# A change to a kernel

A Trainium2 kernel in raw Bass. Each change is traced through the code before it is run; then its result is given, and at the end why.

## The inputs

From the reference program:

~~~python
kernel_name = 'mk_rec_standalone_d1_rec_r8_cf6735'
_drawn_inputs = setup_inputs
def setup_inputs(seed: int=0):
    np.random.seed(seed)
    _w = jnp.asarray
    def _rec_inputs():
        import jax
        import jax.numpy as jnp
        _rk = jax.random.key(seed)
        r_sparse_embed = -0.000928989 + 1.00043 * jax.random.normal(jax.random.fold_in(_rk, 1), (512, 32, 16), jnp.float32)
        return r_sparse_embed
    r_sparse_embed = _rec_inputs()
    def _L0_rec_setup():
        import jax, jax.numpy as jnp
        import numpy as np
        NUM_FIELD = 32
        EMBED_DIM = 16
        BATCH = 256
        def _cin(x0, conv_params, split_flags):
            B, _, D = x0.shape
            x = x0
            results = []
            for (W, b), split in zip(conv_params, split_flags):
                h = x.shape[1]
                z = jnp.einsum('bhd,bmd->bhmd', x, x0).reshape(B, h * x0.shape[1], D)
                xk = jax.nn.relu(jnp.einsum('oc,bcd->bod', W, z) + b[None, :, None])
                if split:
                    half = xk.shape[1] // 2
                    x, xk = (xk[:, :half], xk[:, half:])
                else:
                    x = xk
                results.append(xk)
            return jnp.sum(jnp.concatenate(results, axis=1), axis=2)
        key = jax.random.key(seed)
        ks = jax.random.split(key, 6)
        def xavier(k, shape):
            fan_in, fan_out = (shape[1], shape[0])
            lim = np.sqrt(6.0 / (fan_in + fan_out))
            return jax.random.uniform(k, shape, jnp.float32, -lim, lim)
        sparse_embed = jax.random.normal(ks[0], (BATCH, NUM_FIELD, EMBED_DIM), jnp.float32)
        W1 = xavier(ks[1], (128, NUM_FIELD * 32))
        W2 = xavier(ks[2], (128, NUM_FIELD * 64))
        W3 = xavier(ks[3], (128, NUM_FIELD * 64))
        Wo = jax.random.normal(ks[4], (1, 256), jnp.float32) * np.sqrt(2.0 / (256 + 1))
        return {'sparse_embed': sparse_embed, 'W1': W1, 'b1': jnp.zeros((128,), jnp.float32), 'W2': W2, 'b2': jnp.zeros((128,), jnp.float32), 'W3': W3, 'b3': jnp.zeros((128,), jnp.float32), 'Wo': Wo, 'bo': jnp.zeros((1,), jnp.float32)}
    _L0_rec_all = _L0_rec_setup()
    _L0_rec_in = {k: v for k, v in _L0_rec_all.items() if k in ('W1', 'b1', 'W2', 'b2', 'W3', 'b3', 'Wo', 'bo')}
    del _L0_rec_all
    return {'r_sparse_embed': r_sparse_embed, 'L0_rec_W1': _L0_rec_in['W1'], 'L0_rec_b1': _L0_rec_in['b1'], 'L0_rec_W2': _L0_rec_in['W2'], 'L0_rec_b2': _L0_rec_in['b2'], 'L0_rec_W3': _L0_rec_in['W3'], 'L0_rec_b3': _L0_rec_in['b3'], 'L0_rec_Wo': _L0_rec_in['Wo'], 'L0_rec_bo': _L0_rec_in['bo']}
def setup_inputs(seed=0):
    import zlib
    import numpy as np
    out = dict(_drawn_inputs(seed))
    spreads = {'L0_rec_b1': (0.0, 0.1), 'L0_rec_b2': (0.0, 0.1), 'L0_rec_b3': (0.0, 0.1)}
    factors = {}
    for name, (base, spread) in spreads.items():
        noise = np.random.default_rng([zlib.crc32(name.encode()), seed]).standard_normal(out[name].shape)
        drawn = base * np.exp(spread * noise) if base else spread * noise
        out[name] = jnp.asarray(drawn.astype(out[name].dtype))
    for name, factor in factors.items():
        out[name] = (out[name] * factor).astype(out[name].dtype)
    return out
~~~

## The kernel

This version passes the check below. Parts that the changes do not touch are left out, as marked.

~~~python
from contextlib import ExitStack
import concourse.bass as bass
from concourse import mybir
F32 = mybir.dt.float32
F32R = mybir.dt.float32r
ALU = mybir.AluOpType
ACT = mybir.ActivationFunctionType
AX_X = mybir.AxisListType.X
P = 128
Q = 32
D = 16
BATCH = 512
N = BATCH * D
CH = 512
NCHUNK = N // CH
SAMPLES = CH // D
EARLY = BATCH - SAMPLES
HALF = 64
X_HALF = {1: slice(0, HALF), 2: slice(HALF, P)}
RESULTS = {1: slice(HALF, P), 2: slice(0, HALF), 3: slice(0, P)}
GT = 4
RING = 3
SPLIT = {1: (2,), 2: (3, 3, 3, 3), 3: (3, 3, 3, 3)}
BY_DVE = {1: (1,), 2: (1, 0, 1, 0), 3: (1, 0, 1, 0)}
ZX_BANK = {0: 1, 1: 0, 3: 1, 5: 0, 7: 1}
X_TILE = {1: 2, 2: 3, 3: 3}
POOL_TILE = {1: 3, 2: 1, 3: 1}
QUARTER = {1: 1, 2: 0, 3: 0}
ROWS = 2 * Q
PARTS = 3
ZT = 4
GROUPS = {layer: len(s) for layer, s in SPLIT.items()}
PER_ITER = sum(GROUPS.values())
DVE_PER_ITER = sum(n for by_dve in BY_DVE.values() for n in by_dve)
FIRST = {1: 0, 2: GROUPS[1], 3: GROUPS[1] + GROUPS[2]}
NATIVE_GROUPS = 3
NATIVE_CUT = 2
BSLOTS = 3
XSLOTS = 2
NAT1 = GT - SPLIT[1][0]
XT = GT + 2
XQ = GT
XREP = GT + 1
LOOP = (4, NCHUNK - 2)
LAYERS = {1: (2, 1, 3), 2: (3, 1, 2)}
W_PARTS = {1: (0,), 2: (1, 0), 3: (0, 1)}
def tile_places(layer):
    native = [(g, t) for g, s in enumerate(SPLIT[layer]) for t in range(GT - s)]
    split = [(g, t) for g, s in enumerate(SPLIT[layer]) for t in range(GT - s, GT)]
    return native, split
def split_part(layer, part):
    if layer == 1:
        return slice(0, sum(SPLIT[1]))
    middle = sum(SPLIT[layer][:GROUPS[layer] // 2])
    return (slice(0, middle), slice(middle, sum(SPLIT[layer])))[part]
def layers_of(i):
    return [layer for layer in in_order(i) if exists(i - layer + 1)]
def in_order(i):
    return LAYERS.get(i, (1, 2, 3)) if isinstance(i, int) else (1, 2, 3)
def positions(i):
    return [FIRST[layer] + g for layer in in_order(i) for g in range(GROUPS[layer])]
def groups_before(i):
    if isinstance(i, int) and (i < 2 or i > NCHUNK):
        return sum(GROUPS[layer] for k in range(i) for layer in layers_of(k))
    return i * PER_ITER + (sum(GROUPS[layer] for k in range(2) for layer in layers_of(k)) - 2 * PER_ITER)
def dve_tiles_before(i):
    if isinstance(i, int) and (i < 2 or i > NCHUNK):
        return sum(by_dve for k in range(i) for *_, by_dve in dve_tiles(k))
    return i * DVE_PER_ITER + (sum(by_dve for k in range(2) for *_, by_dve in dve_tiles(k)) - 2 * DVE_PER_ITER)
def dve_tiles(i):
    order = [(layer, g) for layer in layers_of(i) for g in range(GROUPS[layer])]
    return [(layer, g, 0 if is_native(groups_before(i) + k) else BY_DVE[layer][g])
            for k, (layer, g) in enumerate(order)]
def groups_through(layer, c):
    i = c + layer - 1
    if isinstance(i, int):
        here = layers_of(i)
        return groups_before(i) + sum(GROUPS[k] for k in here[:here.index(layer) + 1])
    return groups_before(i) + FIRST[layer] + GROUPS[layer]
def is_native(q):
    return isinstance(q, int) and q < NATIVE_GROUPS
def i_is(i, number):
    return isinstance(i, int) and i == number
def exists(chunk):
    return not isinstance(chunk, int) or 0 <= chunk < NCHUNK
def steps(i):
    found, q, e = [], groups_before(i), dve_tiles_before(i)
    for layer, g, by_dve in dve_tiles(i):
        found.append((FIRST[layer] + g, layer, g, q + len(found), e))
        e = e + by_dve
    return found
def parts_of(layer, g):
    by_dve = BY_DVE[layer][g]
    return GT - SPLIT[layer][g], GT + QUARTER[layer] - by_dve, by_dve
def slot_of(i, k):
    return (groups_before(i) + k) % RING if isinstance(i, int) else k % RING
assert groups_before(2) % RING == 0 and PER_ITER % RING == 0
def iterate(engine, body, last):
    for i in range(LOOP[0]):
        body(i)
    with engine.Fori(LOOP[0], LOOP[1]) as i:
        body(i)
    for i in range(LOOP[1], last + 1):
        body(i)
def cin_kernel(nc, xt, w1, w2, w3, cols, bo, out):
    with ExitStack() as ctx:
        def sb(name, shape, dt=F32):
            return ctx.enter_context(nc.sbuf_tensor(name, shape, dt))
        def sem(name):
            return ctx.enter_context(nc.semaphore(name))
# ... lines 111 to 119 left out
        cols_sb = sb("cols_sb", [P, 5])
        bo_sb = sb("bo_sb", [1, 1])
# ... lines 122 to 126 left out
        x_out = {layer: sb(f"x{layer}_sb", [P, CH]) for layer in (1, 2)}
        results12 = sb("results12", [P, CH])
        results3 = sb("results3", [P, CH])
        a_rep = {2: sb("a2_rep", [P, 2, CH]), 3: sb("a3_rep", [P, 2, CH])}
        z_fifth = results3
        pooled12 = sb("pooled12", [P, BATCH + SAMPLES])
        pooled3 = sb("pooled3", [P, BATCH])
        terms = sb("terms", [P, EARLY])
        ones = sb("ones", [P, 1])
        out_sb = sb("out_sb", [1, BATCH])
        def psum(name, shape):
            return ctx.enter_context(nc.psum_tensor(name, shape, F32))
        x_ps = psum("x_ps", [P, CH])
        a_ps = psum("a_ps", [P, 2, CH])
        zx_ps = psum("zx_ps", [P, 2, CH])
        y_ps = {layer: psum(f"y{layer}_ps", [P, CH]) for layer in (1, 2, 3)}
# ... lines 143 to 147 left out
        bo_loaded = sem("bo_loaded")
        w1_summed = sem("w1_summed")
        w1_rest_summed = sem("w1_rest_summed")
        w_rounded = {layer: sem(f"w{layer}_rounded") for layer in (1, 2, 3)}
        w_split = {layer: sem(f"w{layer}_split") for layer in (1, 2, 3)}
        wq_rounded = sem("wq_rounded")
        wq_made = sem("wq_made")
        x0_loaded = sem("x0_loaded")
        x_loaded = sem("x_loaded")
        b0_loaded = (sem("b0_loaded"), sem("b0_rest_loaded"))
        b_loaded = sem("b_loaded")
        x_in_psum = sem("x_in_psum")
        a_spread = {2: (sem("a2_0_spread"), sem("a2_1_spread")),
                    3: (sem("a3_0_spread"), sem("a3_1_spread"))}
        a_in_psum = {2: (sem("a2_0_in_psum"), sem("a2_1_in_psum")),
                     3: (sem("a3_0_in_psum"), sem("a3_1_in_psum"))}
        z_native_ready = sem("z_native_ready")
# ... lines 165 to 171 left out
        group_used = sem("group_used")
        x_ready = {layer: sem(f"x{layer}_ready") for layer in (1, 2)}
        results_ready = {layer: sem(f"results{layer}_ready") for layer in (1, 2, 3)}
        pooled12_done = sem("pooled12_done")
        pooled3_done = sem("pooled3_done")
        ones_set = sem("ones_set")
        terms_made = sem("terms_made")
        last_begun = sem("last_begun")
        out_summed = sem("out_summed")
        out_ready = sem("out_ready")
        out_stored = sem("out_stored")
        LAST = (NCHUNK - 1) * ROWS * CH
        X_DMAS, B_DMAS, A_DMAS = 8, 4, (2, 3)
        def bank(layer, c):
            return y_ps[2] if layer == 3 and i_is(c, NCHUNK - 1) else y_ps[layer]
        block = ctx.enter_context(nc.Block())
        @block.sync
        def _(sp):
            def rows_of(c, first, partitions, tiles):
                run = bass.AP(xt.tensor, first * CH, partitions + tiles[:-1] + [[1, LAST + tiles[-1][1]]])
                n = bass.ds(c * (ROWS * CH), tiles[-1][1])
                return run[:, n] if len(tiles) == 1 else run[:, :, n]
            def load_x(c):
                if not isinstance(c, int) or c > 1:
                    sp.wait_ge(x_loaded, (c - 1) * (16 * X_DMAS))
                place = (c % XSLOTS) * (XT * CH)
                loaded = x0_loaded if i_is(c, 0) else x_loaded
                for r in range(P // Q):
                    rows = slice(Q * r, Q * r + Q)
                    sp.dma_start(shifted[rows, bass.ds(place, GT * CH)],
                                 rows_of(c, GT * r, [[CH, Q]], [[1, GT * CH]])).then_inc(loaded, 16)
                    sp.dma_start(shifted[rows, bass.ds(place + XQ * CH, 2 * CH)].rearrange("p (t n) -> p t n", t=2),
                                 rows_of(c, Q // 2, [[CH, Q]], [[Q // 2 * CH, 2], [1, CH]])).then_inc(loaded, 16)
            def load_b(c, parts=None):
                if not isinstance(c, int) or c > 1:
                    sp.wait_ge(b_loaded, (c - 1) * (16 * B_DMAS))
                if not isinstance(c, int) or c >= BSLOTS:
                    sp.wait_ge(z_native_ready, groups_before(c))
                for j, end, loaded in parts or ((0, 8, b_loaded),):
                    size = (end - j) * CH
                    dst = b_fac[:, bass.ds((c % BSLOTS) * (8 * CH) + j * CH, size)]
                    for m in range(4):
                        sp.dma_start(dst[Q * m:Q * m + Q], rows_of(c, 8 * m + j, [[0, Q]], [[1, size]])
                                     ).then_inc(loaded, 16)
            def spread(layer, c):
                sp.wait_ge(x_ready[layer], c + 1)
                top = X_HALF[layer].start
                for k, to, rows, count in ((0, 0, 0, 2), (0, 2, 0, 2), (1, 1, 0, 2), (1, 3, 0, 1), (1, 0, 1, 1)):
                    sp.dma_start(a_rep[layer + 1][Q * to:Q * (to + count), k, :],
                                 x_out[layer][top + Q * rows:top + Q * (rows + count), :]
                                 ).then_inc(a_spread[layer + 1][k], 16)
            def load_w(layer, w, part):
                middle = nat[layer] + split_part(layer, 0).stop
                tiles = slice(0, middle) if part == 0 else slice(middle, GT * GROUPS[layer])
                sp.dma_start(w_raw[layer][:, tiles, :], w[:, tiles, :]).then_inc(w_loaded[layer][part], 16)
            load_x(0)
            sp.dma_start(w1_sb[:, 0:2 * NAT1], w1[:, 0:2 * NAT1]).then_inc(w1_loaded, 16)
            sp.dma_start(w1_sb[:, 2 * NAT1:], w1[:, 2 * NAT1:]).then_inc(w1_rest_loaded, 16)
            sp.dma_start(cols_sb[:], cols).then_inc(cols_loaded, 16)
            load_w(2, w2, 0)
            load_b(0, ((0, 4, b0_loaded[0]),))
            def body(i):
                if i_is(i, 0):
                    spread(1, 0)
                    load_b(0, ((4, 8, b0_loaded[1]),))
                    load_w(2, w2, 1)
                    load_x(1)
                    load_w(3, w3, 0)
                    return
                if i_is(i, 1):
                    spread(2, 0)
                    load_w(3, w3, 1)
                    load_x(2)
                    spread(1, 1)
                    load_b(1)
                    sp.dma_start(bo_sb[:], bo).then_inc(bo_loaded, 16)
                    load_x(3)
                    return
                if exists(i):
                    spread(1, i)
                if i_is(i, 2):
                    load_b(2)
                if exists(i + 2):
                    load_x(i + 2)
                if exists(i - 1):
                    spread(2, i - 1)
                if exists(i + 1):
                    load_b(i + 1)
            iterate(sp, body, NCHUNK)
            sp.wait_ge(out_ready, 2)
            sp.dma_start(out.rearrange("b o -> o b"), out_sb[:]).then_inc(out_stored, 16)
            sp.wait_ge(out_stored, 16)
        @block.scalar
        def _(act):
            def x_to_psum(c):
                act.wait_ge(x_loaded, c * (16 * X_DMAS))
                nc.scalar.activation(x_ps[:], shifted[:, bass.ds((c % XSLOTS) * (XT * CH) + XREP * CH, CH)], ACT.Copy
                                     ).then_inc(x_in_psum, 1)
            def a_to_psum(layer, half, c):
                act.wait_ge(a_spread[layer][half], (c + 1) * (16 * A_DMAS[half]))
                nc.scalar.activation(a_ps[:, half, :], a_rep[layer][:, half, :], ACT.Copy
                                     ).then_inc(a_in_psum[layer][half], 1)
            def y_to_sbuf(layer, c):
                act.wait_ge(group_used, groups_through(layer, c))
                if i_is(c, 0) and layer == 1:
                    act.wait_ge(cols_loaded, 16)
                if layer < 3:
                    x = X_HALF[layer]
                    nc.scalar.activation(x_out[layer][x, :], bank(layer, c)[x, :], ACT.Relu,
                                         bias=cols_sb[x, layer - 1:layer]).then_inc(x_ready[layer], 1)
                results, rows = (results12, results12, results3)[layer - 1], RESULTS[layer]
                if layer == 2:
                    act.wait_ge(pooled12_done, c + 1)
                elif not isinstance(c, int) or c > 0:
                    act.wait_ge(pooled12_done if layer == 1 else pooled3_done, c)
                nc.scalar.activation(results[rows, :], bank(layer, c)[rows, :], ACT.Relu,
                                     bias=cols_sb[rows, layer - 1:layer]).then_inc(results_ready[layer], 1)
            def round_w(layer, part):
                if layer > 1:
                    act.wait_ge(w_loaded[layer][part], 16)
                tiles = split_part(layer, part)
                nc.scalar.activation(wh[layer][:, tiles, :], w_raw[layer][:, nat[layer]:, :][:, tiles, :], ACT.Copy
                                     ).then_inc(w_rounded[layer], 1)
            act.wait_ge(w1_rest_summed, 1)
            nc.scalar.activation(wq[:], wq_raw, ACT.Copy).then_inc(wq_rounded, 1)
            round_w(1, 0)
            def body(i):
                here = {step[0]: (step, k) for k, step in enumerate(steps(i))}
                for pos in positions(i):
                    if pos in here and not is_native(here[pos][0][3]):
                        (pos, layer, g, q, e), k = here[pos]
                        slot, (native, end, by_dve) = slot_of(i, k), parts_of(layer, g)
                        act.wait_ge(z_ready, q + 1)
                        nc.scalar.activation(zh[:, slot, 0:end - native, :], z[:, slot, native:end, :], ACT.Copy
                                             ).then_inc(zh_ready, 1)
                        if by_dve:
                            act.wait_ge(zx_ready, e + 1)
                            nc.scalar.activation(zh[:, slot, end - native, :], zx_ps[:, ZX_BANK[pos], :], ACT.Copy
                                                 ).then_inc(zxh_ready, 1)
                    if i_is(i, 0):
                        if pos == 0:
                            y_to_sbuf(1, 0)
                        continue
                    if i_is(i, 1):
                        if pos == 2:
                            a_to_psum(2, 1, 0)
                            round_w(2, 1)
                        if pos == 4:
                            round_w(2, 0)
                            x_to_psum(1)
                            y_to_sbuf(2, 0)
                        if pos == 0:
                            y_to_sbuf(1, 1)
                            round_w(3, 0)
                            a_to_psum(3, 0, 0)
                            a_to_psum(3, 1, 0)
                        continue
                    if i_is(i, 2):
                        if pos == 5:
                            round_w(3, 1)
                        if pos == 7:
                            a_to_psum(2, 0, 1)
                            x_to_psum(2)
                        if pos == 0:
                            a_to_psum(2, 1, 1)
                        if pos == 2:
                            y_to_sbuf(1, 2)
                        if pos == 4:
                            a_to_psum(2, 0, 2)
                            x_to_psum(3)
                        continue
                    if pos == 0 and i_is(i, NCHUNK):
                        act.wait_ge(z_native_ready, groups_before(i))
                    if pos == 0 and exists(i - 1):
                        a_to_psum(2, 1, i - 1)
# ... lines 347 to 364 left out
        def _(pool):
            nc.gpsimd.memset(ones[:], 1.0).then_inc(ones_set, 1)
            pool.wait_ge(w1_rest_loaded, 16)
            nc.gpsimd.tensor_tensor(w_raw[1][:, NAT1:, :], w1_sb[:, 2 * NAT1:GT + NAT1, :],
                                    w1_sb[:, GT + NAT1:2 * GT, :], ALU.add).then_inc(w1_rest_summed, 1)
            def body(i):
                for k, (pos, layer, g, q, e) in enumerate(steps(i)):
                    if is_native(q):
                        continue
                    slot, (native, end, by_dve) = slot_of(i, k), parts_of(layer, g)
                    pool.wait_ge(zh_ready, q - NATIVE_GROUPS + 1)
                    nc.gpsimd.tensor_tensor(zl[:, slot, 0:end - native, :], z[:, slot, native:end, :],
                                            zh[:, slot, 0:end - native, :].bitcast(F32), ALU.subtract
                                            ).then_inc(zl_ready, 1)
            iterate(pool, body, NCHUNK + 1)
        @block.vector
        def _(dve):
            def split_w(layer, part):
                dve.wait_ge(w_rounded[layer], W_PARTS[layer].index(part) + 1)
                tiles = split_part(layer, part)
                nc.vector.tensor_tensor(wl[layer][:, tiles, :], w_raw[layer][:, nat[layer]:, :][:, tiles, :],
                                        wh[layer][:, tiles, :].bitcast(F32), ALU.subtract).then_inc(w_split[layer], 1)
            def pool_dims(results, pooled, rows, block):
                return nc.vector.tensor_reduce(pooled[rows, bass.ds(block * SAMPLES, SAMPLES)],
                                               results[rows, :].rearrange("p (b d) -> p b d", d=D),
                                               AX_X, ALU.add)
            def pool12(i):
                if exists(i):
                    dve.wait_ge(results_ready[1], i + 1)
                if exists(i - 1):
                    dve.wait_ge(results_ready[2], i)
                rows = RESULTS[1] if i_is(i, 0) else RESULTS[2] if i_is(i, NCHUNK) else slice(0, P)
                pool_dims(results12, pooled12, rows, i).then_inc(pooled12_done, 1)
            def early_samples():
                dve.wait_ge(cols_loaded, 16)
                dve.wait_ge(pooled3_done, NCHUNK - 1)
                nc.vector.tensor_scalar(terms[:], pooled3[:, 0:EARLY], cols_sb[:, 4:5], None, ALU.mult
                                        ).then_inc(terms_made, 1)
                dve.wait_ge(pooled12_done, NCHUNK + 1)
                dve.wait_ge(terms_made, 1)
                for rows, first in ((RESULTS[1], 0), (RESULTS[2], SAMPLES)):
                    nc.vector.scalar_tensor_tensor(terms[rows, :], pooled12[rows, first:first + EARLY],
                                                   cols_sb[rows, 3:4], terms[rows, :], ALU.mult, ALU.add
                                                   ).then_inc(terms_made, 1)
                dve.wait_ge(out_summed, 1)
                dve.wait_ge(bo_loaded, 16)
                nc.vector.tensor_scalar(out_sb[:, 0:EARLY], y_ps[1][0:1, 0:EARLY], bo_sb[0:1, 0:1], None, ALU.add
                                        ).then_inc(out_ready, 1)
            def pool3(c):
                dve.wait_ge(results_ready[3], c + 1)
                pool_dims(results3, pooled3, RESULTS[3], c).then_inc(pooled3_done, 1)
            def multiply(dst, factor, others):
                return nc.vector.tensor_tensor(dst, factor.unsqueeze(1).to_broadcast(list(dst.shape)), others,
                                               ALU.mult)
            def product(i, step, k):
                pos, layer, g, q, e = step
                c, slot, (native, end, by_dve) = i - (layer - 1), slot_of(i, k), parts_of(layer, g)
                if layer == 1:
                    others = shifted[:, bass.ds((c % XSLOTS) * (XT * CH), XT * CH)
                                     ].rearrange("p (t n) -> p t n", t=XT)
                    if is_native(q):
                        factor = others[:, XREP, :]
                        dve.wait_ge(x0_loaded, 16 * X_DMAS)
                    else:
                        factor = x_ps[:]
                        dve.wait_ge(x_in_psum, c)
                        dve.wait_ge(x_loaded, c * (16 * X_DMAS))
                else:
                    half, j = divmod(g, GROUPS[layer] // 2)
                    others = b_fac[:, bass.ds((c % BSLOTS) * (8 * CH) + GT * j * CH, GT * CH)
                                   ].rearrange("p (j n) -> p j n", j=GT)
                    if layer == 2 and i_is(c, 0):
                        dve.wait_ge(b0_loaded[j], 16 * B_DMAS)
                    elif layer == 2 and g == 0:
                        dve.wait_ge(b_loaded, c * (16 * B_DMAS))
                    if is_native(q):
                        factor = a_rep[layer][:, half, :]
                        dve.wait_ge(a_spread[layer][half], 16 * A_DMAS[half])
                    else:
                        factor = a_ps[:, half, :]
                        dve.wait_ge(a_in_psum[layer][half], c if layer == 2 and half == 0 else c + 1)
                if not isinstance(q, int) or q >= RING:
                    dve.wait_ge(group_used, q - (RING - 1))
                if is_native(q):
                    multiply(z[:, slot, 0:NATIVE_CUT, :], factor, others[:, 0:NATIVE_CUT, :]
                             ).then_inc(z_native_ready, 1)
                    if i_is(i, 0):
                        dve.wait_ge(w1_loaded, 16)
                        nc.vector.tensor_tensor(w_raw[1][:, 0:NAT1, :], w1_sb[:, 0:NAT1, :],
                                                w1_sb[:, NAT1:2 * NAT1, :], ALU.add).then_inc(w1_summed, 1)
                    multiply(z[:, slot, NATIVE_CUT:, :], factor, others[:, NATIVE_CUT:GT, :]).then_inc(z_ready, 1)
                    if layer == 1:
                        multiply(z_fifth[:].unsqueeze(1), factor, others[:, XQ:XQ + 1, :]).then_inc(z_fifth_ready, 1)
                    return
                pool = POOL_TILE[layer] if by_dve else native
                multiply(z[:, slot, native:end, :], factor, others[:, pool:pool + end - native, :]).then_inc(z_ready, 1)
                if by_dve:
                    done = e - 1 if pos == 1 else e
                    if not isinstance(e, int) or done > 0:
                        dve.wait_ge(zxl_ready, done)
                    bank = ZX_BANK[pos]
                    multiply(zx_ps[:, bank:bank + 1, :], factor, others[:, X_TILE[layer]:X_TILE[layer] + 1, :]
                             ).then_inc(zx_ready, 1)
                multiply(z[:, slot, 0:native, :], factor, others[:, 0:native, :]).then_inc(z_native_ready, 1)
            def subtract(i, step, k):
                pos, layer, g, q, e = step
                slot, (native, end, by_dve) = slot_of(i, k), parts_of(layer, g)
                dve.wait_ge(zxh_ready, e + 1)
                nc.vector.tensor_tensor(zl[:, slot, end - native, :], zx_ps[:, ZX_BANK[pos], :],
                                        zh[:, slot, end - native, :].bitcast(F32), ALU.subtract
                                        ).then_inc(zxl_ready, 1)
            def body(i):
                here = {s[0]: (s, k) for k, s in enumerate(steps(i))}
                before = None
                for pos in positions(i):
                    if pos in here:
                        product(i, *here[pos])
                    if before in here and before in ZX_BANK and not is_native(here[before][0][3]):
                        subtract(i, *here[before])
                    before = pos
                    if i_is(i, 0):
                        if pos == 0:
                            dve.wait_ge(wq_rounded, 1)
                            nc.vector.tensor_tensor(wq[Q:2 * Q, 0, :], wq_raw[Q:2 * Q, 0, :],
                                                    wq[Q:2 * Q, 0, :].bitcast(F32), ALU.subtract).then_inc(wq_made, 1)
                            split_w(1, 0)
                        continue
                    if i_is(i, 1):
                        if pos == 2:
                            pool12(0)
                            split_w(2, 1)
                        if pos == 0:
                            subtract(i, *here[0])
                            split_w(2, 0)
                            split_w(3, 0)
                            break
                        continue
                    if i_is(i, 2):
                        if pos == 5:
                            split_w(3, 1)
                        if pos == 8:
                            pool12(1)
                        continue
                    if pos == (4 if i_is(i, 3) else 1) and exists(i - 2):
                        pool12(i - 1)
                    if pos == (7 if i_is(i, NCHUNK + 1) else 5) and exists(i - 3):
                        pool3(i - 3)
                    if pos == 8 and i_is(i, NCHUNK + 1):
                        early_samples()
            iterate(dve, body, NCHUNK + 2)
            dve.wait_ge(out_summed, 2)
            nc.vector.tensor_scalar(out_sb[:, EARLY:], y_ps[3][0:1, 0:SAMPLES], bo_sb[0:1, 0:1], None, ALU.add
                                    ).then_inc(out_ready, 1)
        @block.tensor
        def _(pe):
            def dot(column, rows, part, first, start=False, stop=False):
                return nc.tensor.matmul(y_ps[3][0:1, 0:SAMPLES], cols_sb[rows, column:column + 1],
                                        part[rows, first:first + SAMPLES], start=start, stop=stop)
            def body(i):
                for k, (pos, layer, g, q, e) in enumerate(steps(i)):
                    if i_is(i, NCHUNK + 1) and g == GROUPS[3] - 1:
                        pe.wait_ge(ones_set, 1)
                        pe.wait_ge(terms_made, 3)
                        nc.tensor.matmul(y_ps[1][0:1, 0:EARLY], ones[:], terms[:], start=True, stop=True
                                         ).then_inc(out_summed, 1)
                        pe.wait_ge(pooled12_done, NCHUNK + 1)
                        pe.wait_ge(results_ready[3], NCHUNK - 1)
                        dot(3, RESULTS[1], pooled12, EARLY, start=True).then_inc(last_begun, 1)
                        pe.wait_ge(last_begun, 1)
                        dot(3, RESULTS[2], pooled12, EARLY + SAMPLES)
                    c, slot, (native, end, by_dve) = i - (layer - 1), slot_of(i, k), parts_of(layer, g)
                    y = bank(layer, c)[:]
                    if g == 0 and layer == 3 and i_is(c, NCHUNK - 1):
                        pe.wait_ge(results_ready[2], NCHUNK)
                    elif g == 0 and (not isinstance(c, int) or c > 0):
                        pe.wait_ge(results_ready[layer], c)
                    natives, splits = tile_places(layer)
                    if is_native(q):
                        if layer == 1:
                            pe.wait_ge(w1_summed, 1)
                        else:
                            pe.wait_ge(w_loaded[layer][0], 16)
                        pe.wait_ge(z_native_ready, q + 1)
                        for t in range(GT):
                            if t == NATIVE_CUT:
                                if layer == 1:
                                    pe.wait_ge(w1_rest_summed, 1)
                                pe.wait_ge(z_ready, q + 1)
                            weights = w_raw[layer][:, (natives + splits).index((g, t)), :]
                            mm = nc.tensor.matmul(y, weights, z[:, slot, t, :], start=(g == 0 and t == 0), stop=False)
                        if layer == 1:
                            pe.wait_ge(z_fifth_ready, c + 1)
                            mm = nc.tensor.matmul(y, wq_raw[:, 1, :], z_fifth[:], start=False, stop=True)
                        mm.then_inc(group_used, 1)
                        continue
                    if i_is(i, 1) and layer == 1:
                        pe.wait_ge(w_split[1], 1)
                        pe.wait_ge(wq_made, 1)
                    if layer == 2 and (i_is(i, 1) and g == 2 or i_is(i, 2) and g == 0):
                        pe.wait_ge(w_split[2], i)
                    if layer == 3 and i_is(i, 2) and g in (0, 2):
                        pe.wait_ge(w_split[3], g // 2 + 1)
                    by_pool = end - native - QUARTER[layer]
                    pool = POOL_TILE[layer] if by_dve else native
                    places = [(t, splits.index((g, pool + t))) for t in range(by_pool)]
                    x_part = end - native
                    x_weights = splits.index((g, X_TILE[layer])) if by_dve else None
                    pe.wait_ge(zh_ready, q - NATIVE_GROUPS + 1)
                    for t, w in places:
                        nc.tensor.matmul(y, wh[layer][:, w, :], zh[:, slot, t, :],
# ... lines 575 to 578 left out
                    if by_dve:
                        pe.wait_ge(zxh_ready, e + 1)
                        for weights in (wh, wl):
                            nc.tensor.matmul(y, weights[layer][:, x_weights, :], zh[:, slot, x_part, :],
                                             start=False, stop=False)
                    pe.wait_ge(z_native_ready, q + 1)
                    for t in range(native):
                        nc.tensor.matmul(y, w_raw[layer][:, natives.index((g, t)), :], z[:, slot, t, :],
                                         start=False, stop=False)
                    last = g == GROUPS[layer] - 1
                    pe.wait_ge(zl_ready, q - NATIVE_GROUPS + 1)
                    for t, w in places:
                        end_here = last and not by_dve and not QUARTER[layer] and t == by_pool - 1
                        mm = nc.tensor.matmul(y, wh[layer][:, w, :], zl[:, slot, t, :], start=False, stop=end_here)
                    if layer == 1:
                        mm = nc.tensor.matmul(y, wq[:, 1, :], zl[:, slot, by_pool, :], start=False,
                                              stop=(last and not by_dve))
                    if by_dve:
                        pe.wait_ge(zxl_ready, e + 1)
                        mm = nc.tensor.matmul(y, wh[layer][:, x_weights, :], zl[:, slot, x_part, :],
                                              start=False, stop=last)
                    mm.then_inc(group_used, 1)
            iterate(pe, body, NCHUNK + 1)
            pe.wait_ge(pooled3_done, NCHUNK)
            dot(4, RESULTS[3], pooled3, EARLY, stop=True).then_inc(out_summed, 1)
def tiles_on_host(w, layer):
    native, split = tile_places(layer)
    return w[:, [g * GT + t for g, t in native + split], :]
def kernel(r_sparse_embed, L0_rec_W1, L0_rec_b1, L0_rec_W2, L0_rec_b2, L0_rec_W3, L0_rec_b3,
           L0_rec_Wo, L0_rec_bo):
# ... lines 609 to 619 left out
    w1q = np.stack([np.tile(W1[:, k, (k + Q // 2) % Q].T, (4, 1))] * 2, axis=1)
    w1b[:Q, 0], w1q[2 * Q:, 0], w1q[Q:, 1] = 0, 0, 0
    def blocks(W, layer):
        w = np.asarray(W).reshape(P, 2, Q, 4, 8).transpose(3, 2, 1, 4, 0)
        w = np.stack([w[m][:, ::-1] if m % 2 else w[m] for m in range(4)])
        return tiles_on_host(w.reshape(P, 16, P), layer)
# ... lines 626 to 636 left out
    args = [nc.dram_tensor(n, a.shape, F32, kind="ExternalInput").ap() for n, a in arrays.items()]
    args.append(nc.dram_tensor("out_dram", (BATCH, 1), F32, kind="ExternalOutput").ap())
# ... lines 639 to 641 left out
~~~

## The check

Each version is built for the chip and then run in the instruction-level simulator with its race detector on. The run must end, and the outputs must be finite and agree with the reference within bounds. A version can fail by a data race, a semaphore race, a deadlock, NaN or inf, wrong values, a read of memory that it has not written, or a refusal by the build. The simulator fills memory that was never written with NaN and refuses most reads of bytes that still belong to an earlier tile. The race detector takes semaphore waits and drains, with what follows from them, as order. Queue order serves between TensorE's matmuls and transposes, except in the row-tile case below; on another engine it does not order a compute instruction's write after an earlier compute instruction's read, whatever the distance. It also counts as data races, when nothing orders them, two engines on one PSUM bank and 32-partition quadrant, reads included; two matmuls from different row tiles of one tiling mode into one bank and quadrant; and two Pool instructions in which different Q7 cores both read or both write the same 16 partitions, the cores being counted from each operand's start partition. A wait on an engine's compute instruction covers its earlier compute instructions. Most reads of SBUF or PSUM bytes last written under another tensor's name are refused, padding included.

## Change 1, to the kernel above

~~~diff
--- before.py
+++ after.py
@@ -43,6 +43,8 @@
 XREP = GT + 1
 LOOP = (4, NCHUNK - 2)
 LAYERS = {1: (2, 1, 3), 2: (3, 1, 2)}
+DIRECT = {2: 2, 3: 1}
+HALVED = 3
 W_PARTS = {1: (0,), 2: (1, 0), 3: (0, 1)}
 def tile_places(layer):
     native = [(g, t) for g, s in enumerate(SPLIT[layer]) for t in range(GT - s)]
@@ -154,7 +156,7 @@
         wq_made = sem("wq_made")
         x0_loaded = sem("x0_loaded")
         x_loaded = sem("x_loaded")
-        b0_loaded = (sem("b0_loaded"), sem("b0_rest_loaded"))
+        b_half_loaded = [(sem(f"b{c}_loaded"), sem(f"b{c}_rest_loaded")) for c in range(HALVED)]
         b_loaded = sem("b_loaded")
         x_in_psum = sem("x_in_psum")
         a_spread = {2: (sem("a2_0_spread"), sem("a2_1_spread")),
@@ -203,8 +205,8 @@
                     sp.dma_start(shifted[rows, bass.ds(place + XQ * CH, 2 * CH)].rearrange("p (t n) -> p t n", t=2),
                                  rows_of(c, Q // 2, [[CH, Q]], [[Q // 2 * CH, 2], [1, CH]])).then_inc(loaded, 16)
             def load_b(c, parts=None):
-                if not isinstance(c, int) or c > 1:
-                    sp.wait_ge(b_loaded, (c - 1) * (16 * B_DMAS))
+                if not isinstance(c, int) or c > HALVED:
+                    sp.wait_ge(b_loaded, (c - HALVED) * (16 * B_DMAS))
                 if not isinstance(c, int) or c >= BSLOTS:
                     sp.wait_ge(z_native_ready, groups_before(c))
                 for j, end, loaded in parts or ((0, 8, b_loaded),):
@@ -224,33 +226,34 @@
                 middle = nat[layer] + split_part(layer, 0).stop
                 tiles = slice(0, middle) if part == 0 else slice(middle, GT * GROUPS[layer])
                 sp.dma_start(w_raw[layer][:, tiles, :], w[:, tiles, :]).then_inc(w_loaded[layer][part], 16)
+            def load_b_half(c, j):
+                load_b(c, ((4 * j, 4 * j + 4, b_half_loaded[c][j]),))
             load_x(0)
             sp.dma_start(w1_sb[:, 0:2 * NAT1], w1[:, 0:2 * NAT1]).then_inc(w1_loaded, 16)
             sp.dma_start(w1_sb[:, 2 * NAT1:], w1[:, 2 * NAT1:]).then_inc(w1_rest_loaded, 16)
             sp.dma_start(cols_sb[:], cols).then_inc(cols_loaded, 16)
             load_w(2, w2, 0)
-            load_b(0, ((0, 4, b0_loaded[0]),))
+            load_b_half(0, 0)
+            load_b_half(0, 1)
+            load_w(2, w2, 1)
+            load_x(1)
+            load_w(3, w3, 0)
+            load_w(3, w3, 1)
+            sp.wait_ge(x_ready[1], 1)
+            load_x(2)
+            load_b_half(1, 0)
+            load_b_half(1, 1)
+            sp.wait_ge(x_ready[1], 2)
+            load_x(3)
+            sp.dma_start(bo_sb[:], bo).then_inc(bo_loaded, 16)
             def body(i):
-                if i_is(i, 0):
-                    spread(1, 0)
-                    load_b(0, ((4, 8, b0_loaded[1]),))
-                    load_w(2, w2, 1)
-                    load_x(1)
-                    load_w(3, w3, 0)
-                    return
-                if i_is(i, 1):
-                    spread(2, 0)
-                    load_w(3, w3, 1)
-                    load_x(2)
-                    spread(1, 1)
-                    load_b(1)
-                    sp.dma_start(bo_sb[:], bo).then_inc(bo_loaded, 16)
-                    load_x(3)
+                if i_is(i, 0) or i_is(i, 1):
                     return
                 if exists(i):
                     spread(1, i)
                 if i_is(i, 2):
-                    load_b(2)
+                    load_b_half(2, 0)
+                    load_b_half(2, 1)
                 if exists(i + 2):
                     load_x(i + 2)
                 if exists(i - 1):
@@ -268,17 +271,26 @@
                 nc.scalar.activation(x_ps[:], shifted[:, bass.ds((c % XSLOTS) * (XT * CH) + XREP * CH, CH)], ACT.Copy
                                      ).then_inc(x_in_psum, 1)
             def a_to_psum(layer, half, c):
-                act.wait_ge(a_spread[layer][half], (c + 1) * (16 * A_DMAS[half]))
+                if isinstance(c, int) and c < DIRECT[layer]:
+                    act.wait_ge(x_ready[layer - 1], c + 1)
+                    top = X_HALF[layer - 1].start
+                    size = (HALF, Q)[half]
+                    for to, row in (((0, 0), (HALF, 0)), ((Q, 0), (2 * Q, Q), (3 * Q, 0), (0, Q)))[half]:
+                        copy = nc.scalar.activation(a_ps[to:to + size, half, :],
+                                                    x_out[layer - 1][top + row:top + row + size, :], ACT.Copy)
+                    copy.then_inc(a_in_psum[layer][half], 1)
+                    return
+                act.wait_ge(a_spread[layer][half], (c + 1 - DIRECT[layer]) * (16 * A_DMAS[half]))
                 nc.scalar.activation(a_ps[:, half, :], a_rep[layer][:, half, :], ACT.Copy
                                      ).then_inc(a_in_psum[layer][half], 1)
-            def y_to_sbuf(layer, c):
+            def x_to_sbuf(layer, c):
                 act.wait_ge(group_used, groups_through(layer, c))
                 if i_is(c, 0) and layer == 1:
                     act.wait_ge(cols_loaded, 16)
-                if layer < 3:
-                    x = X_HALF[layer]
-                    nc.scalar.activation(x_out[layer][x, :], bank(layer, c)[x, :], ACT.Relu,
-                                         bias=cols_sb[x, layer - 1:layer]).then_inc(x_ready[layer], 1)
+                x = X_HALF[layer]
+                nc.scalar.activation(x_out[layer][x, :], bank(layer, c)[x, :], ACT.Relu,
+                                     bias=cols_sb[x, layer - 1:layer]).then_inc(x_ready[layer], 1)
+            def results_to_sbuf(layer, c):
                 results, rows = (results12, results12, results3)[layer - 1], RESULTS[layer]
                 if layer == 2:
                     act.wait_ge(pooled12_done, c + 1)
@@ -286,6 +298,12 @@
                     act.wait_ge(pooled12_done if layer == 1 else pooled3_done, c)
                 nc.scalar.activation(results[rows, :], bank(layer, c)[rows, :], ACT.Relu,
                                      bias=cols_sb[rows, layer - 1:layer]).then_inc(results_ready[layer], 1)
+            def y_to_sbuf(layer, c):
+                if layer < 3:
+                    x_to_sbuf(layer, c)
+                else:
+                    act.wait_ge(group_used, groups_through(layer, c))
+                results_to_sbuf(layer, c)
             def round_w(layer, part):
                 if layer > 1:
                     act.wait_ge(w_loaded[layer][part], 16)
@@ -310,25 +328,29 @@
                                                  ).then_inc(zxh_ready, 1)
                     if i_is(i, 0):
                         if pos == 0:
-                            y_to_sbuf(1, 0)
+                            x_to_sbuf(1, 0)
+                            a_to_psum(2, 0, 0)
+                            results_to_sbuf(1, 0)
+                            a_to_psum(2, 1, 0)
                         continue
                     if i_is(i, 1):
                         if pos == 2:
-                            a_to_psum(2, 1, 0)
                             round_w(2, 1)
                         if pos == 4:
                             round_w(2, 0)
                             x_to_psum(1)
-                            y_to_sbuf(2, 0)
+                            x_to_sbuf(2, 0)
+                            a_to_psum(3, 0, 0)
                         if pos == 0:
-                            y_to_sbuf(1, 1)
                             round_w(3, 0)
-                            a_to_psum(3, 0, 0)
-                            a_to_psum(3, 1, 0)
                         continue
                     if i_is(i, 2):
                         if pos == 5:
+                            a_to_psum(3, 1, 0)
+                        if pos == 6:
                             round_w(3, 1)
+                            results_to_sbuf(2, 0)
+                            y_to_sbuf(1, 1)
                         if pos == 7:
                             a_to_psum(2, 0, 1)
                             x_to_psum(2)
@@ -406,10 +428,6 @@
                     nc.vector.scalar_tensor_tensor(terms[rows, :], pooled12[rows, first:first + EARLY],
                                                    cols_sb[rows, 3:4], terms[rows, :], ALU.mult, ALU.add
                                                    ).then_inc(terms_made, 1)
-                dve.wait_ge(out_summed, 1)
-                dve.wait_ge(bo_loaded, 16)
-                nc.vector.tensor_scalar(out_sb[:, 0:EARLY], y_ps[1][0:1, 0:EARLY], bo_sb[0:1, 0:1], None, ALU.add
-                                        ).then_inc(out_ready, 1)
             def pool3(c):
                 dve.wait_ge(results_ready[3], c + 1)
                 pool_dims(results3, pooled3, RESULTS[3], c).then_inc(pooled3_done, 1)
@@ -433,16 +451,12 @@
                     half, j = divmod(g, GROUPS[layer] // 2)
                     others = b_fac[:, bass.ds((c % BSLOTS) * (8 * CH) + GT * j * CH, GT * CH)
                                    ].rearrange("p (j n) -> p j n", j=GT)
-                    if layer == 2 and i_is(c, 0):
-                        dve.wait_ge(b0_loaded[j], 16 * B_DMAS)
+                    if layer == 2 and isinstance(c, int) and c < HALVED:
+                        dve.wait_ge(b_half_loaded[c][j], 16 * B_DMAS)
                     elif layer == 2 and g == 0:
-                        dve.wait_ge(b_loaded, c * (16 * B_DMAS))
-                    if is_native(q):
-                        factor = a_rep[layer][:, half, :]
-                        dve.wait_ge(a_spread[layer][half], 16 * A_DMAS[half])
-                    else:
-                        factor = a_ps[:, half, :]
-                        dve.wait_ge(a_in_psum[layer][half], c if layer == 2 and half == 0 else c + 1)
+                        dve.wait_ge(b_loaded, (c - HALVED + 1) * (16 * B_DMAS))
+                    factor = a_ps[:, half, :]
+                    dve.wait_ge(a_in_psum[layer][half], c + 1)
                 if not isinstance(q, int) or q >= RING:
                     dve.wait_ge(group_used, q - (RING - 1))
                 if is_native(q):
@@ -459,7 +473,7 @@
                 pool = POOL_TILE[layer] if by_dve else native
                 multiply(z[:, slot, native:end, :], factor, others[:, pool:pool + end - native, :]).then_inc(z_ready, 1)
                 if by_dve:
-                    done = e - 1 if pos == 1 else e
+                    done = e - 1 if pos == 1 or pos == 5 and i_is(i, 2) else e
                     if not isinstance(e, int) or done > 0:
                         dve.wait_ge(zxl_ready, done)
                     bank = ZX_BANK[pos]
@@ -492,15 +506,19 @@
                     if i_is(i, 1):
                         if pos == 2:
                             pool12(0)
+                        if pos == 3:
                             split_w(2, 1)
+                        if pos == 4:
+                            split_w(2, 0)
                         if pos == 0:
-                            subtract(i, *here[0])
-                            split_w(2, 0)
-                            split_w(3, 0)
                             break
                         continue
                     if i_is(i, 2):
                         if pos == 5:
+                            step = [(s, k) for k, s in enumerate(steps(1)) if s[0] == 0]
+                            subtract(1, *step[0])
+                            split_w(3, 0)
+                        if pos == 7:
                             split_w(3, 1)
                         if pos == 8:
                             pool12(1)
@@ -512,6 +530,10 @@
                     if pos == 8 and i_is(i, NCHUNK + 1):
                         early_samples()
             iterate(dve, body, NCHUNK + 2)
+            dve.wait_ge(out_summed, 1)
+            dve.wait_ge(bo_loaded, 16)
+            nc.vector.tensor_scalar(out_sb[:, 0:EARLY], y_ps[1][0:1, 0:EARLY], bo_sb[0:1, 0:1], None, ALU.add
+                                    ).then_inc(out_ready, 1)
             dve.wait_ge(out_summed, 2)
             nc.vector.tensor_scalar(out_sb[:, EARLY:], y_ps[3][0:1, 0:SAMPLES], bo_sb[0:1, 0:1], None, ALU.add
                                     ).then_inc(out_ready, 1)
@@ -522,16 +544,6 @@
                                         part[rows, first:first + SAMPLES], start=start, stop=stop)
             def body(i):
                 for k, (pos, layer, g, q, e) in enumerate(steps(i)):
-                    if i_is(i, NCHUNK + 1) and g == GROUPS[3] - 1:
-                        pe.wait_ge(ones_set, 1)
-                        pe.wait_ge(terms_made, 3)
-                        nc.tensor.matmul(y_ps[1][0:1, 0:EARLY], ones[:], terms[:], start=True, stop=True
-                                         ).then_inc(out_summed, 1)
-                        pe.wait_ge(pooled12_done, NCHUNK + 1)
-                        pe.wait_ge(results_ready[3], NCHUNK - 1)
-                        dot(3, RESULTS[1], pooled12, EARLY, start=True).then_inc(last_begun, 1)
-                        pe.wait_ge(last_begun, 1)
-                        dot(3, RESULTS[2], pooled12, EARLY + SAMPLES)
                     c, slot, (native, end, by_dve) = i - (layer - 1), slot_of(i, k), parts_of(layer, g)
                     y = bank(layer, c)[:]
                     if g == 0 and layer == 3 and i_is(c, NCHUNK - 1):
@@ -599,6 +611,14 @@
                                               start=False, stop=last)
                     mm.then_inc(group_used, 1)
             iterate(pe, body, NCHUNK + 1)
+            pe.wait_ge(pooled12_done, NCHUNK + 1)
+            pe.wait_ge(results_ready[3], NCHUNK - 1)
+            dot(3, RESULTS[1], pooled12, EARLY, start=True).then_inc(last_begun, 1)
+            pe.wait_ge(ones_set, 1)
+            pe.wait_ge(terms_made, 3)
+            nc.tensor.matmul(y_ps[1][0:1, 0:EARLY], ones[:], terms[:], start=True, stop=True).then_inc(out_summed, 1)
+            pe.wait_ge(last_begun, 1)
+            dot(3, RESULTS[2], pooled12, EARLY + SAMPLES)
             pe.wait_ge(pooled3_done, NCHUNK)
             dot(4, RESULTS[3], pooled3, EARLY, stop=True).then_inc(out_summed, 1)
 def tiles_on_host(w, layer):
~~~

### Trace

1. Hunks in order.
- `DIRECT = {2: 2, 3: 1}` and `HALVED = 3` are new.
- `b0_loaded` becomes `b_half_loaded[c][j]` for chunks 0 to 2.
- `load_b`: `b_loaded` counts from chunk 3.
- SP prologue: loads hoisted; `spread(1, 0)`, `spread(2, 0)`, `spread(1, 1)` removed; `x_ready[1]` waits guard `load_x(2)` and `load_x(3)`.
- SP i=2: `load_b(2)` goes in halves.
- `a_to_psum`: direct ScalarE copies `x_out` to `a_ps` for early chunks; `a_spread` counts are shifted.
- `y_to_sbuf` is split into `x_to_sbuf` and `results_to_sbuf`.
- ACT bodies for i=0, 1, 2 are reordered.
- `early_samples` loses its `out_sb` write.
- `product`: new b waits, the factor is always `a_ps`, and the wait is `c + 1`.
- `done` gets an exception for pos 5 at i=2.
- DVE i=1, 2: `split_w` and `subtract(1, ...)` move.
- DVE tail and PE tail: the final sums move after the loop.

2. Group numbering. `GROUPS` is 1, 4, 4 and `FIRST` is 0, 1, 5.
- i=0: q0 is L1c0.
- i=1, order (2,1,3): q1 to q4 are L2c0 at pos 1 to 4, and q5 is L1c1 at pos 0.
- i=2, order (3,1,2): q6 to q9 are L3c0 at pos 5 to 8, q10 is L1c2, q11 to q14 are L2c1.
- q0 to q2 are native.
- DVE tile index e: q3 has 0, q5 has 1, q6 has 2, q8 has 3, q10 has 4.
- `groups_through` gives (1,0)=1, (2,0)=5, (1,1)=6.

3. SP counts.
- `load_b(3)` has c > 3 false, so it does not wait on `b_loaded` and brings it to 64. DVE waits (3-3+1)*64 = 64. `load_b(4)` waits 64 before it issues.
- SP still issues `spread(1, 2)` and `spread(2, 1)` first. ACT waits (2+1-2)*16*A_DMAS for layer 2 and (1+1-1)*16*A_DMAS for layer 3, each one spread's worth.
- Does hoisted `load_x(2)` overwrite slot 0 under a reader? `x_ready[1] >= 1` follows `group_used >= 1`, whose last matmul waited on `z_fifth_ready`, the last DVE reader of slot 0.
- `load_x(3)` follows `x_ready[1] >= 2`, hence `group_used >= 6`, which includes `z_native_ready` for q5. Both slots are safe.
- From chunk 2 on, `x_loaded` is incremented only after the wait on the previous chunk's full count.

4. Direct copies: layout.
- The spread gives half 0 as rows 0:64 at partitions 0 and 64. It gives half 1 as rows 0:64 at 32:96, rows 0:32 at 96 and rows 32:64 at 0.
- The direct table gives (0,0), (64,0) at size 64, and (32,0), (64,32), (96,0), (0,32) at size 32. These match.
- Input and output start in different partitions, at multiples of 32. The Trainium skill does not say whether ScalarE accepts that, so it stays an open build risk.
- The read of `x_out` follows `act.wait_ge(x_ready[layer - 1], c + 1)`.

5. `a_ps` overwrites against DVE readers.
- `a_to_psum(3, 0, 0)` at i=1 pos 4 overwrites half 0, read by q1 and q2. It follows `group_used >= 5`, which covers them.
- `a_to_psum(3, 1, 0)` at i=2 pos 5 overwrites half 1, read by q3 and q4. It follows `z_ready >= 7`, q6's first multiply, which is later in DVE order.
- `a_to_psum(2, 0, 1)` at pos 7 follows `z_ready >= 9`, after q7.
- `a_to_psum(2, 1, 1)` at pos 0 follows `z_ready >= 11`, after q9.
- Counts: `a_in_psum[2][0]` is now also raised for chunk 0, so `c + 1` matches. `a_to_psum(2, 0, 2)` makes it 3. Later ACT lines are left out.

6. `x_out[1]` reuse. `y_to_sbuf(1, 2)` at i=2 pos 2 writes `x_out[1][0:64]`. Its earlier readers were spread DMAs. Now they are ScalarE's own copies in `a_to_psum(2, 0, 1)` and `(2, 1, 1)`. Does a wait cover them?
- The write follows `act.wait_ge(z_ready, q + 1)` with q=12.
- q11 waited `a_in_psum[2][0] >= 2`, so half 0 is covered.
- Half 1 of chunk 1 is first waited on by q13 (g=2, `a_in_psum[2][1] >= 2`), which is later than q12. That path gives nothing.

7. Transitive cover: a wait on any later ACT instruction would cover `a_to_psum(2, 1, 1)`. The ACT order is zh(q10), zxh(q10), `a_to_psum(2, 1, 1)`, zh(q11), zxh(q11), zh(q12), then `x_to_sbuf(1, 2)`.
- ACT waits after the copy are `z_ready >= 12`, `zx_ready >= 6`, `z_ready >= 13` and `group_used >= 11`.
- DVE order is product q10, product q11, subtract(pos 0, waits `zxh_ready >= 5`, which is zxh(q10), before the copy), product q12, subtract(pos 1).
- q11's `zxl_ready` wait is e-1 = 4, DVE's own subtract for q8. q12 waits `group_used >= 10`, PE's q9.
- subtract(pos 1) waits on zxh(q11) but is issued after q12's first multiply.
- `group_used >= 11` is PE's q10, which waited on zh(q10), zxh(q10) and the Pool and DVE work derived from them, all before the copy.
- No chain passes through an ACT instruction at or after `a_to_psum(2, 1, 1)`. By the check's rule, queue order on ScalarE does not order a write after an earlier read. The write to `x_out[1][0:64]` is therefore unordered with those four reads on every schedule.

8. The earlier analogues.
- `y_to_sbuf(1, 1)` at pos 6 against chunk 0's direct reads: q3 waited `a_in_psum[2][1] >= 1`, and ACT later waits `z_ready >= 4`. Covered.
- `x_out[2]` is read by `a_to_psum(3, 1, 0)`, and q8 waits on it. The next write, for L2c1, needs `group_used >= 15`. Covered too.

9. Deadlock before that point?
- `results_to_sbuf(2, 0)` needs `pooled12_done >= 1` from `pool12(0)`, which needs `results_ready[1] >= 1` from i=0.
- PE q3 needs `w_split[2] >= 1`. `split_w(2, 1)` follows product q3 and `round_w(2, 1)` at ACT pos 2, with `W_PARTS[2]` index 0.
- q6 waits `zxl_ready >= 1` (bank 0, last used by q3), supplied after q4. It also waits `group_used >= 4` and `a_in_psum[3][0]`, which needs `group_used >= 5`; PE q4 needs nothing later than DVE's q4 work.
- `subtract(1, ...)` follows q6 and frees PE q5. q8 (bank 1) waits `zxl_ready >= 3`, covering q5's subtract.
- PE q6 needs `split_w(3, 0)`, and q8 needs `split_w(3, 1)` after product q8, with `round_w(3, 1)` at pos 6. `pool12(1)` needs `y_to_sbuf(1, 1)` at the same position. No cycle appears.
- `results_to_sbuf(1, 0)` and `(2, 0)` inherit the `group_used` waits from the earlier `x_to_sbuf`.

10. Tail. After `out_summed >= 1`, DVE reads `y_ps[1]` while PE writes `y_ps[3]`, which is a different bank. `pool3(15)` runs at DVE i=18, before the moved wait, so `dot(4, ...)` is fed. The first `dot` uses rows 64:128 and the second waits `last_begun`. The `ones` matmul between them has no wait on the first but targets `y_ps[1]`.

11. Weighing. The fault certain on every schedule is step 7: `x_to_sbuf(1, 2)` overwrites `x_out[1]` with no ordering after the reads of `a_to_psum(2, 1, 1)`. A refusal of the partition-shifted copies would come earlier but is only possible. The run is expected to stop on a data race in iteration 2.

Verdict before the run: it fails with a data race (chance of passing: 6 in 100).

### Result

The version failed with a data race.

~~~text
RaceCondition: Single-core race (core 0)
WRITE(x1_sb) without proper synchronization with prior op READ(x1_sb) which is Activation instruction #44, but this WRITE is only synchronized with Activation instructions through #41.
Prior Instruction I-449 : ACT Activation out=[dt.float32@a_ps_set+98816:[[1024, 32], [1, 512]]] in=[dt.float32@x1_sb_set:[[512, 32], [1, 512]], 0, 1, 0] func=ActivationFunctionType.Copy 
Current Instruction I-458 : ACT Activation wait:S[group_used]>=11 out=[dt.float32@x1_sb_set:[[512, 64], [1, 512]]] in=[dt.float32@y1_ps_set:[[512, 64], [1, 512]], dt.float32@cols_sb_set:[[5, 64], [1, 1]], 1, 0] func=ActivationFunctionType.Relu  update:S[x1_ready]++1
~~~

## Trying a fix

Step 7 found this. Offset 98816 is 96*1024+512, so READ #44 is the third copy of `a_to_psum(2, 1, 1)`. I-458 is `x_to_sbuf(1, 2)`, synchronized only through #41. It needs ScalarE to wait for `a_in_psum[2][1]` at 2, covering all four copies.

~~~diff
--- before.py
+++ after.py
@@ -358,4 +358,5 @@
                             a_to_psum(2, 1, 1)
                         if pos == 2:
+                            act.wait_ge(a_in_psum[2][1], 2)
                             y_to_sbuf(1, 2)
                         if pos == 4:
~~~

The fourth copy raises `a_in_psum[2][1]` to 2, and a wait on it covers the earlier copies. Both increments precede the wait in ScalarE's own program, so no deadlock arises. The main risk is hidden in the moved tail: `dot(3, RESULTS[2], ...)` now comes after the last `group_used`, so `pooled3_done` no longer covers it before `dot(4, ...)`. Different row spans then rely on queue order. Left-out ScalarE lines add some doubt. Chance of passing: 77 in 100.

The patched version passed the check.

The run confirms that the named lines were the fault and that one wait closes it; the forecast's tail risk brought no failure, and the patched version was not run on a chip. It cures the fault and adds no more order than needed. ScalarE gives up only the chance to begin the rewrite of `x_out[1]` while its last copy still reads. All of change 1 stays, and the printed code shows no other place to mend.

## Why change 1 failed

The deciding rule comes from the check's description: outside TensorE, queue order does not order a compute instruction's write after an earlier compute instruction's read. In the kernel before the change the readers were the `spread` DMAs, and `a_to_psum` waited on ScalarE for their full `a_spread` count before this write.

Harm on a chip is unsettled: the Trainium skill ("PSUM — Partial Sum Buffer") calls ScalarE's queue strict FIFO, and no run here was made on a chip.

The trace in hindsight. Steps 6 and 7 decided it, naming the write and the reads, and both hold.

Step 9 is false in "bank 0, last used by q3": q3 is pos 3 and `ZX_BANK[3]` is 1. Bank 0 has no user before q6, since q1 (pos 1) is native. The no-deadlock conclusion stands.

Step 4's doubt is settled for the build, which accepted the partition-shifted copies. The patched version keeps the tail of step 10 unchanged and passed with it. Step 8's wait for the chunk 1 write of `x_out[2]` is printed in `x_to_sbuf` (`groups_through(2, 1)` = 6 + 9 = 15); only the line that calls it is left out. Step 5 left the later counts open, since those ScalarE lines are not printed.

To carry over. When a change moves the reader of a buffer from a DMA to the engine that later rewrites it, check that the rewrite waits on the increment of the last read or of a later compute instruction of that engine, directly or through a chain, or that an explicit drain stands between them. Check each half and each special-cased chunk separately, since the wait on the DMA's semaphore that used to order them is gone.
